# A change to a kernel

A Trainium2 kernel in raw Bass. Each change is traced through the code before it is run; then its result is given, and at the end why.

## The inputs

From the reference program:

~~~python
kernel_name = 'mk_seq_postln_d1_jaxref_r8_5776bb'
_drawn_inputs = setup_inputs
def setup_inputs(seed: int=0):
    np.random.seed(seed)
    _w = jnp.asarray
    def _L0_attn_setup():
        import jax, jax.numpy as jnp
        import numpy as np
        EMBED_DIM = 128
        VALUE_DIM = 256
        NUM_HEADS = 8
        KEY_DIM = EMBED_DIM // NUM_HEADS
        HEAD_DIM = VALUE_DIM // NUM_HEADS
        EPS = 1e-05
        B, S = (2, 256)
        def _xavier(k, shape, gain):
            a = gain * np.sqrt(6.0 / (shape[0] + shape[1]))
            return jax.random.uniform(k, shape, jnp.float32, -a, a)
        def _rel_pos(slen):
            lin = jnp.linspace(0.0, 1.0, KEY_DIM // 2)
            angle = jnp.repeat(1.0 / 10000.0 ** lin, 2)
            decay = jnp.log1p(-2.0 ** (-5.0 - jnp.arange(NUM_HEADS, dtype=jnp.float32)))
            idx = jnp.arange(slen, dtype=jnp.float32)
            sin = jnp.sin(idx[:, None] * angle[None, :])
            cos = jnp.cos(idx[:, None] * angle[None, :])
            diff = idx[:, None] - idx[None, :]
            m = jnp.where(diff[None] >= 0, jnp.exp(diff[None] * decay[:, None, None]), 0.0)
            m = m / jnp.sqrt(m.sum(-1, keepdims=True))
            return (sin, cos, m)
        def _rotate_every_two(x):
            x1 = x[..., ::2]
            x2 = x[..., 1::2]
            return jnp.stack((-x2, x1), axis=-1).reshape(x.shape)
        key = jax.random.key(seed)
        ks = jax.random.split(key, 6)
        g = 2.0 ** (-2.5)
        return {'x': jax.random.normal(ks[0], (B, S, EMBED_DIM), jnp.float32), 'wq': _xavier(ks[1], (EMBED_DIM, EMBED_DIM), g), 'wk': _xavier(ks[2], (EMBED_DIM, EMBED_DIM), g), 'wv': _xavier(ks[3], (EMBED_DIM, VALUE_DIM), g), 'wg': _xavier(ks[4], (EMBED_DIM, VALUE_DIM), g), 'wo': _xavier(ks[5], (VALUE_DIM, EMBED_DIM), 1.0)}
    _L0_attn_in = _L0_attn_setup()
    def _L0_ffn_setup():
        import jax, jax.numpy as jnp
        import numpy as np
        E = 8
        H = 128
        F = 128
        K = 2
        B, T = (2, 128)
        key = jax.random.key(seed)
        k1, k2, k3, k4 = jax.random.split(key, 4)
        return {'hidden_states': jax.random.normal(k1, (B, T, H), dtype=jnp.float32), 'router_weight': jax.random.normal(k2, (E, H), dtype=jnp.float32), 'gate_up_proj': jax.random.normal(k3, (E, 2 * F, H), dtype=jnp.float32), 'down_proj': jax.random.normal(k4, (E, H, F), dtype=jnp.float32)}
    _L0_ffn_in = _L0_ffn_setup()
    _d = {'L0_attn_x': _L0_attn_in['x'], 'L0_attn_wq': _L0_attn_in['wq'], 'L0_attn_wk': _L0_attn_in['wk'], 'L0_attn_wv': _L0_attn_in['wv'], 'L0_attn_wg': _L0_attn_in['wg'], 'L0_attn_wo': _L0_attn_in['wo'], 'L0_ffn_router_weight': _L0_ffn_in['router_weight'], 'L0_ffn_gate_up_proj': _L0_ffn_in['gate_up_proj'], 'L0_ffn_down_proj': _L0_ffn_in['down_proj']}
    _x0 = _d['L0_attn_x']
    _d['L0_attn_x'] = jax.random.normal(jax.random.fold_in(jax.random.key(seed), 1), (8, 1024, 128), dtype=_x0.dtype)
    del _x0
    return _d
def setup_inputs(seed=0):
    import zlib
    import numpy as np
    out = dict(_drawn_inputs(seed))
    spreads = {}
    factors = {}
    for name, (base, spread) in spreads.items():
        noise = np.random.default_rng([zlib.crc32(name.encode()), seed]).standard_normal(out[name].shape)
        drawn = base * np.exp(spread * noise) if base else spread * noise
        out[name] = jnp.asarray(drawn.astype(out[name].dtype))
    for name, factor in factors.items():
        out[name] = (out[name] * factor).astype(out[name].dtype)
    return out
~~~

## The kernel

This version passes the check below. Parts that the changes do not touch are left out, as marked.

~~~python
from contextlib import ExitStack
import numpy as np
import concourse.bass as bass
from concourse import mybir
F32 = mybir.dt.float32
F32R = mybir.dt.float32r
BF16 = mybir.dt.bfloat16
I32 = mybir.dt.int32
ALU = mybir.AluOpType
ACT = mybir.ActivationFunctionType
AX_X = mybir.AxisListType.X
ds = bass.ds
B, S, D = 8, 1024, 128
H, KD, HD = 8, 16, 32
V = H * HD
HA = HD + 1
E, F = 8, 128
P = 128
POS = S // P
PAIRS = POS // 2
NPAIR = B * PAIRS
GROUPS = NPAIR // 2
GT = 4 * P
NCH = B * POS
EPS = 1e-5
RSQRT_MAGIC = float(0x5F3759DF)
NEWTON_LINKS = 2 + 3 * 3 + 1
LN_STATS, LN_COMBINE, LN_APPLY = 4, 6, 4
C_ID, C_TRI, C_DECAY = 0, 128, 256
C_GAMMA = C_DECAY + H * HA
C_EVEN, C_ODD = C_GAMMA + 1, C_GAMMA + 2
C_GUARD = C_ODD + 1
C_IDX = C_GUARD + POS * H
C_SEL = C_IDX + E
C_END = C_SEL + E * P
def shape_constants():
# ... lines 37 to 62 left out
    for table in (np.cos(phase), np.sin(phase) * sign):
        q = np.tile(table, (1, H))
        k = (kscale[:, :, None] * table[:, None, :]).reshape(S, H * KD)
        both = np.concatenate([q, k], axis=1).reshape(POS, P, 2 * D)
        out.append(both.transpose(1, 0, 2).reshape(P, POS * 2 * D).astype(np.float32))
    return c, out[0], out[1]
def wait(eng, sem, value):
    if isinstance(value, int) and value <= 0:
        return
    eng.wait_ge(sem, value)
def within(n, end):
    return not isinstance(n, int) or 0 <= n < end
class Chain:
    def __init__(self, eng, sem, base):
        self.eng, self.sem, self.base, self.n = eng, sem, base, 0
# ... lines 78 to 80 left out
    def wait(self):
        wait(self.eng, self.sem, self.base + self.n)
# ... lines 83 to 97 left out
def layernorm_stats(dve, chain, rows, stats):
    for c, x in enumerate(rows):
        chain.step(dve.bn_stats(out=stats[:, c, :], in_=x))
# ... lines 101 to 110 left out
def layernorm_apply(dve, chain, rows, mv, r, outs):
    for c, x in enumerate(rows):
        chain.step(dve.tensor_scalar(outs[c], x, mv[:, c, 0:1], r[:, c:c + 1], ALU.subtract, ALU.mult))
def setup(nc, sb, sem, args, T):
    ld, done = sem("const_loaded"), sem("split_done")
    loads = [sem(f"weights_loaded{i}") for i in range(5)]
    T["experts_loaded"] = sem("experts_loaded")
    part, ones = sem("hi_part_done"), sem("ones_done")
    with nc.Block() as block:
        @block.sync
        def _(sp):
            sp.dma_start(T["consts"][:], args["consts"]).then_inc(ld, 16)
            sp.dma_start(T["wall"][:], args["wall"]).then_inc(loads[0], 16)
            sp.dma_start(T["rw"][:], args["rw"]).then_inc(loads[1], 16)
            sp.dma_start(T["wo"][:], args["wo"]).then_inc(loads[2], 16)
            sp.dma_start(T["cos"][:], args["cos"]).then_inc(loads[3], 16)
            sp.dma_start(T["sin"][:], args["sin"]).then_inc(loads[4], 16)
            sp.wait_ge(ld, 16)
            for s in loads:
                sp.wait_ge(s, 16)
            sp.dma_start(T["experts"][:, 0:E * 2 * F], args["gu"]).then_inc(T["experts_loaded"], 16)
            sp.dma_start(T["experts"][:, E * 2 * F:], args["dp"]).then_inc(T["experts_loaded"], 16)
        @block.scalar
        def _(act):
            act.wait_ge(loads[0], 16)
            act.activation(T["wall_hi"][:], T["wall"][:], ACT.Copy).then_inc(part, 1)
        @block.gpsimd
        def _(pool):
            for n in range(2):
                pool.memset(T["v32"][n][:, :, :, HD:HA], 1.0).then_inc(ones, 1)
                pool.memset(T["v_hi"][n][:, :, :, HD:HA], 1.0).then_inc(ones, 1)
                pool.memset(T["v_lo"][n][:, :, :, HD:HA], 0.0).then_inc(ones, 1)
            pool.memset(T["minus_half"][:], -0.5).then_inc(ones, 1)
            pool.wait_ge(ones, 7)
        @block.vector
        def _(dve):
            for n in ("rw_hi", "rw_lo"):
                dve.memset(T[n][:].bitcast(F32), 0.0).then_inc(done, 1)
            dve.wait_ge(loads[1], 16)
            dve.wait_ge(done, 2)
            dve.tensor_copy(T["rw_hi"][:, 0:E], T["rw"][:]).then_inc(done, 1)
            dve.wait_ge(done, 3)
            dve.tensor_tensor(T["rw_lo"][:, 0:E], T["rw"][:], T["rw_hi"][:, 0:E].bitcast(F32),
                              ALU.subtract).then_inc(done, 1)
            dve.wait_ge(part, 1)
            dve.tensor_tensor(T["wall_lo"][:], T["wall"][:], T["wall_hi"][:].bitcast(F32),
                              ALU.subtract).then_inc(done, 1)
            dve.wait_ge(ld, 16)
            dve.tensor_copy(T["sel"][:], T["consts"][0:2 * E, C_SEL:]).then_inc(done, 1)
            dve.wait_ge(done, 6)
def attention(nc, st, sb, ps, sem, args, T):
# ... lines 162 to 172 left out
    gate = [sb(f"gate{i}", [P, 4, V], F32) for i in range(2)]
    q32 = [sb(f"q32_{i}", [P, 2, P], F32) for i in range(2)]
    q_hi = [sb(f"q_hi{i}", [P, 2, 2, P], F32R) for i in range(2)]
    q_lo = [sb(f"q_lo{i}", [P, 2, 2, P], F32R) for i in range(2)]
# ... lines 177 to 196 left out
    ps_o, ps_vg, ps_qk, ps_t = ps("ps_o", [P, 4 * P]), ps("ps_vg", [P, 4 * P]), ps("ps_qk", [P, 4 * P]), ps("ps_t", [P, 4 * P])
# ... lines 198 to 201 left out
    rope_done, qktok_done, qkT_done = sem("rope_done"), sem("qktok_done"), sem("qkT_done")
    qkhi_done, qklo_done = sem("qkhi_done"), sem("qklo_done")
    v_done, vlo_done = sem("v_done"), sem("vlo_done")
    scores_done, s32_done = sem("scores_done"), sem("s32_done")
    shi_done, slo_done = sem("shi_done"), sem("slo_done")
    kv_done, kv_read, state_done = sem("kv_done"), sem("kv_read"), sem("state_done")
    o_done, osb_done, ms_done = sem("o_done"), sem("osb_done"), sem("ms_done")
    rms_chain, gate_done, gated_done = sem("rms_chain"), sem("gate_done"), sem("gated_done")
    gT_done, gT_read, wo_done = sem("gT_done"), sem("gT_read"), sem("wo_done")
# ... lines 211 to 214 left out
    RMS_SUM = 3
    RMS_LINKS = RMS_SUM + NEWTON_LINKS
    LN_LINKS = 1 + LN_STATS + LN_COMBINE + LN_APPLY
    def steps(eng, body):
        for pp in range(-2, PAIRS):
            body(0, pp)
        for pp in range(PAIRS):
            body(1, pp)
        with eng.Fori(2, B - 1) as b:
            for pp in range(PAIRS):
                body(b, pp)
        for pp in range(PAIRS):
            body(B - 1, pp)
        for pp in range(PAIRS + 1):
            body(B, pp)
    def tail(b, pp):
        g = 2 * b + pp // 2
        if pp % 2 == 0:
            return g - 1, g - 2, g - 3
        return g - 1, g - 2
    def kv_before(b, pp):
        return (POS - 1) * b + min(2 * max(pp, 0), POS - 1)
    with nc.Block() as block:
        @block.sync
        def _(sp):
            def body(b, pp):
                n = PAIRS * b + pp
                if within(n + 2, NPAIR):
                    i = pp % 2
                    wait(sp, xhi_done, n + 1)
                    wait(sp, xlo_done, n + 1)
                    sp.dma_start(xT[i][:], args["xT"][:, ds((n + 2) * 2 * P, 2 * P)]).then_inc(xT_loaded[i], 16)
                if within(n, NPAIR) and pp % 2 == 1:
                    g = 2 * b + pp // 2
                    wait(sp, ln_chain, LN_LINKS * (g - 2) + 1)
                    sp.dma_start(x_tok[pp // 2 % 2][:],
                                 args["x"][ds(g * GT, GT), :].rearrange("(c p) d -> p c d", p=P)
                                 ).then_inc(x_tok_loaded[pp // 2 % 2], 16)
            steps(sp, body)
        @block.tensor
        def _(pe):
            def three_pass(out, w_hi, w_lo, x_hi, x_lo, first=True, last=True):
                pe.matmul(out, w_hi, x_hi, start=first, stop=False)
                pe.matmul(out, w_hi, x_lo, start=False, stop=False)
                return pe.matmul(out, w_lo, x_hi, start=False, stop=last)
            def project_vg(n, i, c):
                x = slice(c * P, (c + 1) * P)
                three_pass(ps_vg[:], xT_hi[i][:, x], xT_lo[i][:, x], T["wall_hi"][:, 2 * D:],
                           T["wall_lo"][:, 2 * D:]).then_inc(vg_proj, 1)
            def tail_part(b, pp, part):
                if pp % 2 == 0:
                    g = tail(b, pp)[2]
                    if part == 0 and within(g, GROUPS):
                        pe.wait_ge(lgT_read, g + 1)
                        for c in range(4):
                            mm = pe.transpose(ps_t[:, c * P:(c + 1) * P], lgT[:, c * P:(c + 1) * P], ident)
                        mm.then_inc(lg_done, 1)
                    return
                g = tail(b, pp)[0]
                if not within(g, GROUPS):
                    return
                if part == 0:
                    pe.wait_ge(gated_done, g + 1)
                    wait(pe, h1hi_done, g)
                    wait(pe, h1lo_done, g)
                else:
                    pe.wait_ge(gT_read, 2 * g + 1)
                for k in range(4):
                    mm = pe.transpose(ps_t[:, k * P:(k + 1) * P],
                                      gated[:, 2 * part + k // 2, (k % 2) * P:(k % 2 + 1) * P], ident)
                mm.then_inc(gT_done, 1)
                if part == 1:
                    pe.wait_ge(gT_read, 2 * g + 2)
                    for c in range(4):
                        for k in range(2):
                            mm = pe.matmul(ps_t[:, c * P:(c + 1) * P], gT[:, c, k, :], T["wo"][:, k * D:(k + 1) * D],
                                           start=(k == 0), stop=(k == 1))
                    mm.then_inc(wo_done, 1)
            def body(b, pp):
                n = PAIRS * b + pp
                i, j = pp % 2, (pp + 1) % 2
                main, front = within(n, NPAIR), within(n + 1, NPAIR)
                ahead = within(n + 2, NPAIR)
                def update(c):
                    pos = 2 * pp + c
                    if pos < POS - 1:
                        wait(pe, kv_read, (POS - 1) * b + pos)
                        pe.matmul(ps_vg[:, 0:H * HA], qk_tok[i][:, c, D:2 * D],
                                  v32[i][:, c, :, :].rearrange("p h a -> p (h a)"),
                                  start=True, stop=True).then_inc(kv_done, 1)
                def values(c):
                    pos, m = 2 * pp + c, 2 * n + c
                    pe.wait_ge(vlo_done, m + 1)
                    wait(pe, osb_done, 2 * m)
                    for h in range(H):
                        if c == 0 and h % 2 == 0:
                            pe.wait_ge(shi_done, 4 * n + h // 2 + 1)
                            pe.wait_ge(slo_done, 4 * n + h // 2 + 1)
                        cols = slice((2 * c + h % 2) * P, (2 * c + h % 2 + 1) * P)
                        o = ps_o[:, h * HA:(h + 1) * HA]
                        for k, (s, v) in enumerate(((s_hi, v_hi), (s_hi, v_lo), (s_lo, v_hi))):
                            mm = pe.matmul(o, s[h // 2][:, cols], v[i][:, c, h, :], start=(h == 0 and k == 0),
                                           stop=(pos == 0), skip_group_check=True)
                    if pos:
                        if pos == 1:
                            pe.wait_ge(kv_read, (POS - 1) * b + 1)
                        else:
                            pe.wait_ge(state_done, (POS - 2) * b + pos - 1)
                        mm = pe.matmul(ps_o[:, 0:H * HA], q32[i][:, c, :], state[pos % 2][:],
                                       start=False, stop=True, skip_group_check=True)
                    mm.then_inc(o_done, 1)
                if main:
                    for g in range(4):
                        wait(pe, s32_done, 4 * (n - 1) + g + 1)
                        rows = slice(32 * g, 32 * g + 32)
                        for c in range(2):
                            mm = three_pass(ps_s[g][:, c * 2 * P:(c + 1) * 2 * P], k_hi[i][rows, c, :],
                                            k_lo[i][rows, c, :], q_hi[i][rows, c, :, :], q_lo[i][rows, c, :, :])
                        mm.then_inc(scores_done, 1)
                if front:
                    pe.wait_ge(qktok_done, n + 2)
                    for k in range(4):
                        mm = pe.transpose(ps_qk[:, k * P:(k + 1) * P],
                                          qk_tok[j][:, k % 2, (k // 2) * D:(k // 2 + 1) * D], ident)
                    mm.then_inc(qkT_done, 1)
                    pe.wait_ge(v_done, 6 * (n + 1) + 3)
                    project_vg(n + 1, j, 1)
                if pp % 2 == 0:
                    _, summed, routed = tail(b, pp)
                    if within(routed, GROUPS):
                        pe.wait_ge(h1hi_done, routed + 1)
                        pe.wait_ge(h1lo_done, routed + 1)
                        if within(summed, GROUPS):
                            pe.wait_ge(ln_chain, LN_LINKS * summed + 1)
                        at = ds(routed * GT, GT)
                        three_pass(ps_t[:], T["rw_hi"][:], T["rw_lo"][:], T["h1T_hi"][:, at],
                                   T["h1T_lo"][:, at]).then_inc(lgT_done, 1)
                else:
                    g = tail(b, pp)[1]
                    if within(g, GROUPS):
                        pe.wait_ge(ln_chain, LN_LINKS * (g + 1))
                        wait(pe, lg_read, g)
                        for c in range(4):
                            mm = pe.transpose(ps_t[:, c * P:(c + 1) * P], h1[:, c, :], ident)
                        mm.then_inc(h1T_done, 1)
                if front and main:
                    pe.wait_ge(v_done, 6 * (n + 2))
                if main:
                    update(0)
                if ahead:
                    pe.wait_ge(xhi_done, n + 3)
                    pe.wait_ge(xlo_done, n + 3)
                    wait(pe, qkhi_done, 4 * (n + 2))
                    wait(pe, qklo_done, 3 * (n + 2))
                    for c in range(2):
                        x = slice(c * P, (c + 1) * P)
                        mm = three_pass(ps_qk[:, c * 2 * D:(c + 1) * 2 * D], xT_hi[i][:, x], xT_lo[i][:, x],
                                        T["wall_hi"][:, 0:2 * D], T["wall_lo"][:, 0:2 * D])
                    mm.then_inc(qk_proj, 1)
                if main:
                    update(1)
                    values(0)
                if ahead:
                    wait(pe, v_done, 6 * (n + 2))
                    wait(pe, kv_read, kv_before(b, pp + 1))
                    project_vg(n + 2, i, 0)
                tail_part(b, pp, 0)
                if main:
                    values(1)
                tail_part(b, pp, 1)
            steps(pe, body)
        @block.scalar
        def _(act):
            def read_vg(b, pp, j, c):
                n = PAIRS * b + pp
                act.wait_ge(vg_proj, 2 * (n + 1) + c + 1)
                if c == 0:
                    wait(act, o_done, 2 * n)
                    wait(act, vlo_done, 2 * n)
                v = ps_vg[:, 0:V].rearrange("p (h d) -> p h d", d=HD)
                act.activation(v32[j][:, c, :, 0:HD], v, ACT.Copy).then_inc(v_done, 1)
                act.activation(v_hi[j][:, c, :, 0:HD], v, ACT.Copy).then_inc(v_done, 1)
                wait(act, gate_done, 2 * b + (pp + 1) // 2 - 1)
                act.activation(gate[(pp + 1) // 2 % 2][:, 2 * j + c, :], ps_vg[:, V:2 * V], ACT.Silu
                               ).then_inc(v_done, 1)
            def tail_part(b, pp, part):
                g = tail(b, pp)[2 if pp % 2 == 0 else 0]
                if not within(g, GROUPS):
                    return
                if pp % 2 == 1:
                    if part == 0:
                        wait(act, wo_done, g)
                    act.wait_ge(gT_done, 2 * g + part + 1)
                    act.activation(gT[:, 2 * part:2 * part + 2, :, :],
                                   ps_t[:].rearrange("p (c k i) -> p c k i", c=2, k=2), ACT.Copy
                                   ).then_inc(gT_read, 1)
                elif part == 0:
                    act.wait_ge(lg_done, g + 1)
                    act.activation(T["logits"][:, ds(g * 4 * E, 4 * E)].rearrange("p (c e) -> p c e", e=E),
                                   ps_t[:].rearrange("p (c e) -> p c e", e=P)[:, :, 0:E], ACT.Copy).then_inc(lg_read, 1)
            def body(b, pp):
                n = PAIRS * b + pp
                i, j = pp % 2, (pp + 1) % 2
                main, front = within(n, NPAIR), within(n + 1, NPAIR)
                if front:
                    read_vg(b, pp, j, 0)
                if within(n + 2, NPAIR):
                    act.wait_ge(xT_loaded[i], 16 * (2 * b + (pp + 2) // 2 + 1))
                    wait(act, vg_proj, 2 * (n + 1))
                    wait(act, xlo_done, n + 1)
                    act.activation(xT_hi[i][:], xT[i][:], ACT.Copy).then_inc(xhi_done, 1)
                if main:
                    wait(act, o_done, 2 * n)
                    for g in range(4):
                        act.wait_ge(s32_done, 4 * n + g + 1)
                        act.activation(s_hi[g][:], s32[g][:], ACT.Copy).then_inc(shi_done, 1)
                if front:
                    act.wait_ge(qkT_done, n + 2)
                    q = ps_qk[:, 0:2 * P].rearrange("p (c i) -> p c i", c=2)
                    k = ps_qk[:, 2 * P:].rearrange("p (c i) -> p c i", c=2)
                    act.activation(q32[j][:], q, ACT.Copy).then_inc(qkhi_done, 1)
                    for par in range(2):
                        act.activation(q_hi[j][:, :, par, :], q, ACT.Copy, scale=par_mask[par]).then_inc(qkhi_done, 1)
                    act.activation(k_hi[j][:], k, ACT.Copy).then_inc(qkhi_done, 1)
                if front:
                    read_vg(b, pp, j, 1)
                g = tail(b, pp)[2 if pp % 2 == 0 else 1]
                if pp % 2 == 0 and within(g, GROUPS):
                    act.wait_ge(lgT_done, g + 1)
                    wait(act, lg_done, g)
                    act.activation(lgT[:], ps_t[:], ACT.Copy).then_inc(lgT_read, 1)
                if pp % 2 == 1 and within(g, GROUPS):
                    act.wait_ge(h1T_done, g + 1)
                    act.activation(T["h1T_hi"][:, ds(g * GT, GT)], ps_t[:], ACT.Copy).then_inc(h1hi_done, 1)
                if main:
                    if pp % 2 == 0:
                        wait(act, gated_done, 2 * b + pp // 2 - 1)
                    for c in range(2):
                        m = 2 * n + c
                        act.wait_ge(o_done, m + 1)
                        o = ps_o[:, 0:H * HA].rearrange("p (h a) -> p h a", a=HA)
                        act.activation(o_sb[pp // 2 % 2][:, 2 * i + c, :, :], o, ACT.Copy).then_inc(osb_done, 1)
                        wait(act, ms_done, m - 1)
                        act.activation(o_sq[c][:], o[:, :, 0:HD], ACT.Square).then_inc(osb_done, 1)
                        tail_part(b, pp, c)
                if not main:
                    tail_part(b, pp, 0)
                    tail_part(b, pp, 1)
            steps(act, body)
        @block.gpsimd
        def _(pool):
            def v_lower(n, j, c):
                pool.wait_ge(v_done, 6 * (n + 1) + 3 * c + 2)
                pool.tensor_tensor(v_lo[j][:, c, :, 0:HD], v32[j][:, c, :, 0:HD], v_hi[j][:, c, :, 0:HD],
                                   ALU.subtract).then_inc(vlo_done, 1)
            def body(b, pp):
                n = PAIRS * b + pp
                i, j = pp % 2, (pp + 1) % 2
                main, front = within(n, NPAIR), within(n + 1, NPAIR)
                if within(n + 2, NPAIR):
                    pool.wait_ge(xhi_done, n + 3)
                    pool.tensor_tensor(xT_lo[i][:], xT[i][:], xT_hi[i][:].bitcast(F32), ALU.subtract
                                       ).then_inc(xlo_done, 1)
                if main:
                    wait(pool, o_done, 2 * n)
                    for g in range(4):
                        pool.wait_ge(shi_done, 4 * n + g + 1)
                        pool.tensor_tensor(s_lo[g][:], s32[g][:], s_hi[g][:], ALU.subtract).then_inc(slo_done, 1)
                if front:
                    v_lower(n, j, 0)
                    v_lower(n, j, 1)
                if within(n + 2, NPAIR):
                    pool.wait_ge(rope_done, 2 * (n + 3))
                    wait(pool, kv_done, kv_before(b, pp + 1))
                    pool.tensor_tensor(qk_tok[i][:].rearrange("p c d -> p (c d)"), rot_a[:], rot_b[:], ALU.add
                                       ).then_inc(qktok_done, 1)
                if pp % 2 == 0:
                    g, summed, _ = tail(b, pp)
                    if within(g, GROUPS):
                        pool.wait_ge(rms_chain, RMS_LINKS * (g + 1))
                        pool.wait_ge(v_done, 6 * 2 * (g + 1))
                        wait(pool, gT_done, 2 * g)
                        r = rms_r[:].rearrange("p (h o) -> p h o", o=1).broadcast_to([P, 4 * H, HD])
                        by_head = "p c (h d) -> p (c h) d"
                        pool.tensor_tensor(gated[:].rearrange(by_head, d=HD),
                                           gate[(pp // 2 - 1) % 2][:].rearrange(by_head, d=HD), r, ALU.mult
                                           ).then_inc(gate_done, 1)
                    if within(summed, GROUPS):
                        pool.wait_ge(ln_chain, LN_LINKS * (summed + 1) - LN_APPLY)
                        pool.tensor_tensor(ln_r[:], ln_v[:], T["minus_half"][:], ALU.pow).then_inc(ln_r_done, 1)
            steps(pool, body)
        @block.vector
        def _(dve):
            def body(b, pp):
                n = PAIRS * b + pp
                i, j = pp % 2, (pp + 1) % 2
                main, front = within(n, NPAIR), within(n + 1, NPAIR)
                even = pp % 2 == 0
                rooted, summed = (tail(b, pp)[0], tail(b, pp)[1]) if even else (-1, -1)
                gating, applied = (-1, -1) if even else tail(b, pp)
                newton = Chain(dve, rms_chain, RMS_LINKS * rooted + RMS_SUM)
                def newton_link():
                    if not within(rooted, GROUPS) or newton.n == NEWTON_LINKS:
                        return
                    if newton.n == 1:
                        wait(dve, gate_done, rooted)
                    newton.wait()
                    newton.step(newton_rsqrt(dve, newton.n, rms_v[:], rms_r[:], rms_t[:], float(HD) ** 0.5))
                newton_link()
                if main:
                    for g in range(4):
                        newton_link()
                        dve.wait_ge(scores_done, 4 * n + g + 1)
                        wait(dve, slo_done, 4 * (n - 1) + g + 1)
                        dve.tensor_tensor(s32[g][:].rearrange("p (r i) -> p r i", i=P),
                                          ps_s[g][:].rearrange("p (r i) -> p r i", i=P), tri, ALU.mult
                                          ).then_inc(s32_done, 1)
                rows = [resid[:, c, :] for c in range(4)]
                if within(summed, GROUPS):
                    ln = Chain(dve, ln_chain, LN_LINKS * summed)
                    ln.wait()
                    dve.wait_ge(wo_done, summed + 1)
                    dve.wait_ge(x_tok_loaded[pp // 2 % 2], 16 * (b + pp // 2 // 2))
                    ln.step(dve.tensor_tensor(resid[:].rearrange("p c d -> p (c d)"), ps_t[:],
                                              x_tok[pp // 2 % 2][:].rearrange("p c d -> p (c d)"), ALU.add))
                    newton_link()
                    ln.wait()
                    layernorm_stats(dve, ln, rows, ln_st)
                if within(applied, GROUPS):
                    ln = Chain(dve, ln_chain, LN_LINKS * (applied + 1) - LN_APPLY)
                    ln.wait()
                    dve.wait_ge(ln_r_done, applied + 1)
                    wait(dve, h1T_done, applied)
                    layernorm_apply(dve, ln, rows, ln_mv, ln_r, [h1[:, c, :] for c in range(4)])
                newton_link()
                if front:
                    dve.wait_ge(qkhi_done, 4 * (n + 2))
                    q = ps_qk[:, 0:2 * P].rearrange("p (c i) -> p c i", c=2)
                    k = ps_qk[:, 2 * P:].rearrange("p (c i) -> p c i", c=2)
                    for par in range(2):
                        dve.scalar_tensor_tensor(out=q_lo[j][:, :, par, :], in0=q, scalar=par_mask[par],
                                                 in1=q_hi[j][:, :, par, :].bitcast(F32), op0=ALU.mult,
                                                 op1=ALU.subtract).then_inc(qklo_done, 1)
                        newton_link()
                    dve.tensor_tensor(k_lo[j][:], k, k_hi[j][:].bitcast(F32), ALU.subtract).then_inc(qklo_done, 1)
                if within(summed, GROUPS):
                    wait(dve, ln_r_done, summed)
                    layernorm_combine(dve, Chain(dve, ln_chain, LN_LINKS * summed + 1 + LN_STATS), ln_st, ln_mv,
                                      ln_v, ln_t)
                if within(applied, GROUPS):
                    dve.wait_ge(h1hi_done, applied + 1)
                    at = ds(applied * GT, GT)
                    dve.tensor_tensor(T["h1T_lo"][:, at], ps_t[:], T["h1T_hi"][:, at].bitcast(F32), ALU.subtract
                                      ).then_inc(h1lo_done, 1)
                def state_update(c):
                    pos, m = 2 * pp + c, 2 * n + c
                    newton_link()
                    if pos < POS - 1:
                        dve.wait_ge(kv_done, (POS - 1) * b + pos + 1)
                        wait(dve, o_done, m)
                        wait(dve, state_done, (POS - 2) * b + max(pos - 1, 0))
                        out = state[1] if pos == 0 else kv_masked
                        dve.tensor_tensor(out[:], ps_vg[:, 0:H * HA], con[:, C_DECAY:C_GAMMA], ALU.mult
                                          ).then_inc(kv_read, 1)
                        newton_link()
                        if pos:
                            dve.wait_ge(kv_read, (POS - 1) * b + pos + 1)
                            dve.scalar_tensor_tensor(out=state[(pos + 1) % 2][:], in0=state[pos % 2][:],
                                                     scalar=con[:, C_GAMMA:C_GAMMA + 1], in1=kv_masked[:],
                                                     op0=ALU.mult, op1=ALU.add).then_inc(state_done, 1)
                if main:
                    state_update(0)
                if within(n + 2, NPAIR):
                    dve.wait_ge(qk_proj, n + 3)
                    wait(dve, qktok_done, n + 2)
                    at = slice((pp + 2) % PAIRS * 4 * D, ((pp + 2) % PAIRS + 1) * 4 * D)
                    two = "p (d t) -> p d t"
                    dve.tensor_tensor(rot_a[:], ps_qk[:], T["cos"][:, at], ALU.mult).then_inc(rope_done, 1)
                    newton_link()
                    dve.tensor_tensor(rot_b[:].rearrange(two, t=2), ps_qk[:].rearrange(two, t=2)[:, :, ::-1],
                                      T["sin"][:, at].rearrange(two, t=2), ALU.mult).then_inc(rope_done, 1)
                if within(gating, GROUPS):
                    dve.wait_ge(gate_done, gating + 1)
                    gv = gated[:].rearrange("p c (h d) -> p c h d", d=HD)
                    dve.tensor_tensor(gv, o_sb[(pp // 2 - 1) % 2][:, :, :, 0:HD], gv, ALU.mult
                                      ).then_inc(gated_done, 1)
                if main:
                    state_update(1)
                    for c in range(2):
                        newton_link()
                        dve.wait_ge(osb_done, 2 * (2 * n + c + 1))
                        dve.tensor_reduce(o_ms[pp // 2 % 2][:, 2 * i + c, :], o_sq[c][:], AX_X, ALU.add
                                          ).then_inc(ms_done, 1)
                if within(rooted, GROUPS):
                    while newton.n < NEWTON_LINKS:
                        newton_link()
                if main and not even:
                    g = 2 * b + pp // 2
                    link = Chain(dve, rms_chain, RMS_LINKS * g)
                    link.wait()
                    dve.wait_ge(ms_done, 4 * (g + 1))
                    v = rms_v[:].rearrange("p (c h) -> p c h", h=H)
                    total = o_sb[pp // 2 % 2][:, :, :, HD]
                    guard = con[:, C_GUARD + pp // 2 * 4 * H:C_GUARD + (pp // 2 + 1) * 4 * H]
                    link(dve.scalar_tensor_tensor(out=v, in0=total, scalar=HD * EPS, in1=total,
                                                  op0=ALU.mult, op1=ALU.mult))
                    link(dve.tensor_tensor(rms_v[:], rms_v[:], guard, ALU.max))
                    link.step(dve.tensor_tensor(v, v, o_ms[pp // 2 % 2][:], ALU.add))
            steps(dve, body)
def routing(nc, sb, ps, sem, T):
    W = NCH * E
    lg = T["logits"]
    con = T["consts"]
    by = "p (n e) -> p n e"
    hot1, hot2, tmp, left = (sb(n, [P, W], F32) for n in ("hot1", "hot2", "tmp", "left"))
    top1, top2, at, gap, ratio, den, w1, w2 = (sb(n, [P, NCH], F32) for n in (
        "top1", "top2", "at", "gap", "ratio", "den", "w1", "w2"))
    wts = sb("wts", [P, W], F32)
    parts = sb("parts", [P, NCH, 2 * E], F32R)
    banks = [ps(f"ps_w{n}", [2 * E, GT]) for n in range(8)]
    chain, exp_done, parts_done = sem("routing_chain"), sem("exp_done"), sem("parts_done")
    tr_done, read_even, read_odd = sem("weights_transposed"), sem("read_even"), sem("read_odd")
    ehi, elo = sem("experts_hi_done"), sem("experts_lo_done")
    idx = con[:, C_IDX:C_IDX + E].rearrange("p (o e) -> p o e", o=1).broadcast_to([P, NCH, E])
    def each(col):
        return col[:].rearrange("p (n o) -> p n o", o=1).broadcast_to([P, NCH, E])
    def table(t):
        return t[:].rearrange(by, e=E)
    QUARTER = E * 3 * F // 4
    with nc.Block() as block:
        @block.vector
        def _(dve):
            link = Chain(dve, chain, 0)
            scores = lg
            for top, hot in ((top1, hot1), (top2, hot2)):
                link(dve.tensor_reduce(top[:], table(scores), AX_X, ALU.max))
                link(dve.tensor_tensor(table(tmp), table(scores), each(top), ALU.is_equal))
                link(dve.tensor_tensor(table(tmp), table(tmp), idx, ALU.mult))
                link(dve.tensor_reduce(at[:], table(tmp), AX_X, ALU.max))
                link(dve.tensor_tensor(table(hot), idx, each(at), ALU.is_equal))
                if top is top1:
                    link(dve.scalar_tensor_tensor(out=left[:], in0=hot[:], scalar=-3.0e38, in1=lg[:],
                                                  op0=ALU.mult, op1=ALU.add))
                    scores = left
            link(dve.tensor_tensor(gap[:], top2[:], top1[:], ALU.subtract))
            dve.wait_ge(exp_done, 1)
            link(dve.tensor_scalar(den[:], ratio[:], 1.0, None, ALU.add))
            link(dve.reciprocal(w1[:], den[:]))
            link(dve.tensor_tensor(w2[:], ratio[:], w1[:], ALU.mult))
            link(dve.tensor_tensor(table(hot1), table(hot1), each(w1), ALU.mult))
            link(dve.tensor_tensor(table(hot2), table(hot2), each(w2), ALU.mult))
            link(dve.tensor_tensor(wts[:], hot1[:], hot2[:], ALU.add))
            link(dve.tensor_copy(parts[:, :, 0:E], table(wts)))
            dve.tensor_tensor(parts[:, :, E:2 * E], table(wts), parts[:, :, 0:E].bitcast(F32), ALU.subtract
                              ).then_inc(parts_done, 1)
            for g in range(1, GROUPS, 2):
                dve.wait_ge(tr_done, g + 1)
                dve.tensor_copy(T["wT"][:, g * GT:(g + 1) * GT], banks[g % 8][:]).then_inc(read_odd, 1)
            dve.wait_ge(read_odd, GROUPS // 2)
        @block.scalar
        def _(act):
            act.wait_ge(T["experts_loaded"], 32)
            for n in range(4):
                part = slice(n * QUARTER, (n + 1) * QUARTER)
                act.activation(T["experts_hi"][:, part], T["experts"][:, part], ACT.Copy).then_inc(ehi, 1)
            act.wait_ge(chain, 12)
            act.activation(ratio[:], gap[:], ACT.Exp).then_inc(exp_done, 1)
            for g in range(0, GROUPS, 2):
                act.wait_ge(tr_done, g + 1)
                act.activation(T["wT"][:, g * GT:(g + 1) * GT], banks[g % 8][:], ACT.Copy).then_inc(read_even, 1)
            act.wait_ge(read_even, GROUPS // 2)
        @block.gpsimd
        def _(pool):
            for n in range(4):
                part = slice(n * QUARTER, (n + 1) * QUARTER)
                pool.wait_ge(ehi, n + 1)
                pool.tensor_tensor(T["experts_lo"][:, part], T["experts"][:, part],
                                   T["experts_hi"][:, part].bitcast(F32), ALU.subtract).then_inc(elo, 1)
            pool.wait_ge(elo, 4)
        @block.tensor
        def _(pe):
            pe.wait_ge(parts_done, 1)
            for g in range(GROUPS):
                wait(pe, read_odd if g % 2 else read_even, (g - 8) // 2 + 1)
                for c in range(4):
                    mm = pe.transpose(banks[g % 8][:, c * P:(c + 1) * P], parts[:, 4 * g + c, :].bitcast(F32),
                                      con[:, C_ID:C_ID + P])
                mm.then_inc(tr_done, 1)
def experts(nc, sb, ps, sem, args, T):
# ... lines 704 to 726 left out
    LN_LINKS = LN_STATS + LN_COMBINE + LN_APPLY
    ROUND = 2 * E
    TURNS = GROUPS // 2
    STEPS = GROUPS * E
    def steps(eng, body, ahead):
        for k in range(-ahead, ROUND):
            body(0, k)
        with eng.Fori(1, TURNS - 1) as t:
            for k in range(ROUND):
                body(t, k)
        for k in range(ROUND):
            body(TURNS - 1, k)
        for k in range(6):
            body(TURNS, k)
    with nc.Block() as block:
        @block.tensor
        def _(pe):
            def three_pass(out, w_hi, w_lo, x_hi, x_lo, first=True, last=True):
                pe.matmul(out, w_hi, x_hi, start=first, stop=False)
                pe.matmul(out, w_lo, x_hi, start=False, stop=False)
                return pe.matmul(out, w_hi, x_lo, start=False, stop=last)
            def body(t, k):
                n = ROUND * t + k
                if within(n + 2, STEPS):
                    e, i = (k + 2) % E, k % 2
                    at = ds((2 * t + (k + 2) // E) * GT, GT)
                    hi, lo = T["experts_hi"], T["experts_lo"]
                    xh, xl = T["h1T_hi"][:, at], T["h1T_lo"][:, at]
                    g = slice(e * 2 * F, e * 2 * F + F)
                    u = slice(e * 2 * F + F, (e + 1) * 2 * F)
                    wait(pe, silu_done, n + 1)
                    wait(pe, wsb_done, n + 1)
                    three_pass(ps_gate[i][:], hi[:, g], lo[:, g], xh, xl).then_inc(gate_mm, 1)
                    pe.matmul(ps_w[i][:], T["sel"][:, e * P:(e + 1) * P], T["wT"][:, at], start=True, stop=True
                              ).then_inc(w_mm, 1)
                    wait(pe, uw_done, n + 1)
                    three_pass(ps_up[i][:], hi[:, u], lo[:, u], xh, xl).then_inc(up_mm, 1)
                if within(n - 1, STEPS):
                    e, i = (k - 1) % E, (k - 1) % 2
                    w = slice(E * 2 * F + e * D, E * 2 * F + (e + 1) * D)
                    pe.wait_ge(alo_done, n)
                    pe.matmul(ps_acc[(k - 1) // E % 2][:], T["experts_hi"][:, w], a_lo[i][:], start=False,
                              stop=(e == E - 1)).then_inc(down_mm, 1)
                if within(n, STEPS):
                    e, i = k % E, k % 2
                    w = slice(E * 2 * F + e * D, E * 2 * F + (e + 1) * D)
                    acc = ps_acc[k // E % 2][:]
                    pe.wait_ge(ahi_done, n + 1)
                    if e == 0:
                        wait(pe, ztok_done, 2 * t + k // E - 1)
                    hi, lo = T["experts_hi"], T["experts_lo"]
                    pe.matmul(acc, hi[:, w], a_hi[i][:], start=(e == 0), stop=False)
                    pe.matmul(acc, lo[:, w], a_hi[i][:], start=False, stop=False)
                done = 2 * t + k // E - 1
                if k % E == 2 and within(done, GROUPS):
                    pe.wait_ge(z_done, done + 1)
                    bank = ps_acc[(k // E - 1) % 2]
                    for c in range(4):
                        mm = pe.transpose(bank[:, c * P:(c + 1) * P], z[:, c * P:(c + 1) * P], ident)
                    mm.then_inc(zT_done, 1)
            steps(pe, body, 2)
        @block.scalar
        def _(act):
            def body(t, k):
                n = ROUND * t + k
                if within(n + 1, STEPS):
                    i = (k + 1) % 2
                    act.wait_ge(gate_mm, n + 2)
                    wait(act, a_done, n)
                    act.activation(act_s[i][:], ps_gate[i][:], ACT.Silu).then_inc(silu_done, 1)
                    act.wait_ge(w_mm, n + 2)
                    wait(act, uw_done, n)
                    act.activation(w_sb[i][:], ps_w[i][:], ACT.Copy).then_inc(wsb_done, 1)
                if within(n, STEPS):
                    i = k % 2
                    act.wait_ge(a_done, n + 1)
                    wait(act, down_mm, n - 1)
                    act.activation(a_hi[i][:], a32[i][:], ACT.Copy).then_inc(ahi_done, 1)
                done = 2 * t + k // E - 1
                if k % E == 2 and within(done, GROUPS):
                    act.wait_ge(zT_done, done + 1)
                    wait(act, ln_chain, LN_LINKS * done)
                    act.activation(z_tok[:], ps_acc[(k // E - 1) % 2][:], ACT.Copy).then_inc(ztok_done, 1)
            steps(act, body, 1)
        @block.gpsimd
        def _(pool):
            def body(t, k):
                n = ROUND * t + k
                if within(n, STEPS):
                    i = k % 2
                    pool.wait_ge(ahi_done, n + 1)
                    wait(pool, down_mm, n - 1)
                    pool.tensor_tensor(a_lo[i][:], a32[i][:], a_hi[i][:].bitcast(F32), ALU.subtract
                                       ).then_inc(alo_done, 1)
                done = 2 * t + k // E - 1
                if k % E == 4 and within(done, GROUPS):
                    pool.wait_ge(ln_chain, LN_LINKS * done + LN_STATS + LN_COMBINE)
                    pool.tensor_tensor(ln_r[:], ln_v[:], T["minus_half"][:], ALU.pow).then_inc(ln_r_done, 1)
            steps(pool, body, 0)
        @block.vector
        def _(dve):
            def body(t, k):
                n = ROUND * t + k
                if within(n, STEPS):
                    i = k % 2
                    dve.wait_ge(wsb_done, n + 1)
                    dve.wait_ge(up_mm, n + 1)
                    wait(dve, a_done, n)
                    dve.tensor_tensor(uw[:], w_sb[i][:], ps_up[i][:], ALU.mult).then_inc(uw_done, 1)
                    dve.wait_ge(uw_done, n + 1)
                    dve.wait_ge(silu_done, n + 1)
                    wait(dve, alo_done, n - 1)
                    dve.tensor_tensor(a32[i][:], act_s[i][:], uw[:], ALU.mult).then_inc(a_done, 1)
                done, i = 2 * t + k // E - 1, (k // E - 1) % 2
                if k % E == 1 and within(done, GROUPS):
                    at = ds(done * GT, GT)
                    dve.wait_ge(down_mm, E * (done + 1))
                    wait(dve, z_done, done)
                    dve.tensor_tensor(z1[:], ps_acc[i][:], T["h1T_hi"][:, at].bitcast(F32), ALU.add
                                      ).then_inc(z1_done, 1)
                    dve.wait_ge(z1_done, done + 1)
                    wait(dve, zT_done, done)
                    dve.tensor_tensor(z[:], z1[:], T["h1T_lo"][:, at].bitcast(F32), ALU.add).then_inc(z_done, 1)
                rows = [z_tok[:, c * P:(c + 1) * P] for c in range(4)]
                if k % E == 3 and within(done, GROUPS):
                    dve.wait_ge(ztok_done, done + 1)
                    layernorm_stats(dve, Chain(dve, ln_chain, LN_LINKS * done), rows, ln_st)
                if k % E == 4 and within(done, GROUPS):
                    wait(dve, ln_r_done, done)
                    layernorm_combine(dve, Chain(dve, ln_chain, LN_LINKS * done + LN_STATS), ln_st, ln_mv,
                                      ln_v, ln_t)
                if k % E == 5 and within(done, GROUPS):
                    dve.wait_ge(ln_chain, LN_LINKS * done + LN_STATS + LN_COMBINE)
                    dve.wait_ge(ln_r_done, done + 1)
                    wait(dve, stored[i], 16 * (t + (k // E - 1) // 2))
                    layernorm_apply(dve, Chain(dve, ln_chain, LN_LINKS * done + LN_STATS + LN_COMBINE), rows,
                                    ln_mv, ln_r, [y[i][:, c, :] for c in range(4)])
            steps(dve, body, 0)
        @block.sync
        def _(sp):
            def store(g, i):
                sp.wait_ge(ln_chain, LN_LINKS * (g + 1))
                sp.dma_start(args["out"][ds(g * GT, GT), :].rearrange("(c p) d -> p c d", p=P), y[i][:]
                             ).then_inc(stored[i], 16)
            with sp.Fori(0, TURNS) as t:
                for i in range(2):
                    store(2 * t + i, i)
            for i in range(2):
                sp.wait_ge(stored[i], 16 * TURNS)
def build(nc, args):
    T = {}
    with ExitStack() as keep:
        def pool_of(stack):
            def sb(name, shape, dt):
                return stack.enter_context(nc.sbuf_tensor(name, shape, dt))
            def ps(name, shape):
                return stack.enter_context(nc.psum_tensor(name, shape, F32))
            return sb, ps
        def sem(name):
            return keep.enter_context(nc.semaphore(name))
# ... lines 887 to 914 left out
def kernel(**inputs):
# ... lines 916 to 931 left out
    args = {n: nc.dram_tensor(f"in_{n}", v.shape, mybir.dt.from_np(v.dtype), kind="ExternalInput").ap()
            for n, v in arrays.items()}
    args["out"] = nc.dram_tensor("out_y", (B * S, D), F32, kind="ExternalOutput").ap()
# ... lines 935 to 938 left out
~~~

## The check

Each version is built for the chip and then run in the instruction-level simulator with its race detector on. The run must end, and the outputs must be finite and agree with the reference within bounds. A version can fail by a data race, a semaphore race, a deadlock, NaN or inf, wrong values, a read of memory that it has not written, or a refusal by the build. The simulator fills memory that was never written with NaN and refuses most reads of bytes that still belong to an earlier tile.

## Change 1, to the kernel above

~~~diff
--- before.py
+++ after.py
@@ -283,7 +283,9 @@
                     mm = pe.transpose(ps_t[:, k * P:(k + 1) * P],
                                       gated[:, 2 * part + k // 2, (k % 2) * P:(k % 2 + 1) * P], ident)
                 mm.then_inc(gT_done, 1)
-                if part == 1:
+            def project_out(b, pp):
+                g = tail(b, pp)[0]
+                if within(g, GROUPS):
                     pe.wait_ge(gT_read, 2 * g + 2)
                     for c in range(4):
                         for k in range(2):
@@ -323,8 +325,21 @@
                         mm = pe.matmul(ps_o[:, 0:H * HA], q32[i][:, c, :], state[pos % 2][:],
                                        start=False, stop=True, skip_group_check=True)
                     mm.then_inc(o_done, 1)
-                if main:
+                def first_vg():
+                    if ahead:
+                        wait(pe, v_done, 6 * (n + 2))
+                        wait(pe, kv_read, kv_before(b, pp + 1))
+                        project_vg(n + 2, i, 0)
+                def second_vg():
+                    if front:
+                        pe.wait_ge(v_done, 6 * (n + 1) + 3)
+                        project_vg(n + 1, j, 1)
+                if not main:
+                    second_vg()
+                else:
                     for g in range(4):
+                        if g == 2:
+                            second_vg()
                         wait(pe, s32_done, 4 * (n - 1) + g + 1)
                         rows = slice(32 * g, 32 * g + 32)
                         for c in range(2):
@@ -337,8 +352,6 @@
                         mm = pe.transpose(ps_qk[:, k * P:(k + 1) * P],
                                           qk_tok[j][:, k % 2, (k // 2) * D:(k // 2 + 1) * D], ident)
                     mm.then_inc(qkT_done, 1)
-                    pe.wait_ge(v_done, 6 * (n + 1) + 3)
-                    project_vg(n + 1, j, 1)
                 if pp % 2 == 0:
                     _, summed, routed = tail(b, pp)
                     if within(routed, GROUPS):
@@ -374,14 +387,15 @@
                 if main:
                     update(1)
                     values(0)
-                if ahead:
-                    wait(pe, v_done, 6 * (n + 2))
-                    wait(pe, kv_read, kv_before(b, pp + 1))
-                    project_vg(n + 2, i, 0)
+                if pp % 2 == 0:
+                    first_vg()
                 tail_part(b, pp, 0)
                 if main:
                     values(1)
-                tail_part(b, pp, 1)
+                if pp % 2 == 1:
+                    tail_part(b, pp, 1)
+                    first_vg()
+                    project_out(b, pp)
             steps(pe, body)
         @block.scalar
         def _(act):
@@ -426,17 +440,19 @@
                 if main:
                     wait(act, o_done, 2 * n)
                     for g in range(4):
+                        if g == 2 and front:
+                            read_vg(b, pp, j, 1)
                         act.wait_ge(s32_done, 4 * n + g + 1)
                         act.activation(s_hi[g][:], s32[g][:], ACT.Copy).then_inc(shi_done, 1)
                 if front:
                     act.wait_ge(qkT_done, n + 2)
                     q = ps_qk[:, 0:2 * P].rearrange("p (c i) -> p c i", c=2)
                     k = ps_qk[:, 2 * P:].rearrange("p (c i) -> p c i", c=2)
-                    act.activation(q32[j][:], q, ACT.Copy).then_inc(qkhi_done, 1)
                     for par in range(2):
                         act.activation(q_hi[j][:, :, par, :], q, ACT.Copy, scale=par_mask[par]).then_inc(qkhi_done, 1)
                     act.activation(k_hi[j][:], k, ACT.Copy).then_inc(qkhi_done, 1)
-                if front:
+                    act.activation(q32[j][:], q, ACT.Copy).then_inc(qkhi_done, 1)
+                if front and not main:
                     read_vg(b, pp, j, 1)
                 g = tail(b, pp)[2 if pp % 2 == 0 else 1]
                 if pp % 2 == 0 and within(g, GROUPS):
@@ -548,14 +564,15 @@
                     layernorm_apply(dve, ln, rows, ln_mv, ln_r, [h1[:, c, :] for c in range(4)])
                 newton_link()
                 if front:
-                    dve.wait_ge(qkhi_done, 4 * (n + 2))
                     q = ps_qk[:, 0:2 * P].rearrange("p (c i) -> p c i", c=2)
                     k = ps_qk[:, 2 * P:].rearrange("p (c i) -> p c i", c=2)
                     for par in range(2):
+                        dve.wait_ge(qkhi_done, 4 * (n + 1) + par + 1)
                         dve.scalar_tensor_tensor(out=q_lo[j][:, :, par, :], in0=q, scalar=par_mask[par],
                                                  in1=q_hi[j][:, :, par, :].bitcast(F32), op0=ALU.mult,
                                                  op1=ALU.subtract).then_inc(qklo_done, 1)
                         newton_link()
+                    dve.wait_ge(qkhi_done, 4 * (n + 1) + 3)
                     dve.tensor_tensor(k_lo[j][:], k, k_hi[j][:].bitcast(F32), ALU.subtract).then_inc(qklo_done, 1)
                 if within(summed, GROUPS):
                     wait(dve, ln_r_done, summed)
@@ -571,7 +588,8 @@
                     newton_link()
                     if pos < POS - 1:
                         dve.wait_ge(kv_done, (POS - 1) * b + pos + 1)
-                        wait(dve, o_done, m)
+                        if pos == 0:
+                            wait(dve, o_done, m)
                         wait(dve, state_done, (POS - 2) * b + max(pos - 1, 0))
                         out = state[1] if pos == 0 else kv_masked
                         dve.tensor_tensor(out[:], ps_vg[:, 0:H * HA], con[:, C_DECAY:C_GAMMA], ALU.mult
@@ -579,6 +597,7 @@
                         newton_link()
                         if pos:
                             dve.wait_ge(kv_read, (POS - 1) * b + pos + 1)
+                            wait(dve, o_done, m)
                             dve.scalar_tensor_tensor(out=state[(pos + 1) % 2][:], in0=state[pos % 2][:],
                                                      scalar=con[:, C_GAMMA:C_GAMMA + 1], in1=kv_masked[:],
                                                      op0=ALU.mult, op1=ALU.add).then_inc(state_done, 1)
~~~

### Trace

1. Hunks in order.
 - PE: the `wo` matmuls leave `tail_part` for `project_out` (`ps_t`, `gT_read`, `wo_done`).
 - PE: `first_vg` and `second_vg` are defined; the second runs between score groups 1 and 2 (`ps_vg`, `v_done`, `vg_proj`).
 - PE: the old second projection after the `qkT_done` transposes goes.
 - PE: on odd `pp`, `first_vg` follows `tail_part(b, pp, 1)`, then `project_out`.
 - ACT: `read_vg(b, pp, j, 1)` moves between `s_hi` copies 1 and 2; `q32` becomes the last of four `qkhi_done` steps.
 - DVE: `q_lo` and `k_lo` wait on `qkhi_done` step by step (`ps_qk`).
 - DVE: for `pos > 0`, the `o_done` wait moves to the state write.

2. `project_out`: is work lost or run for the wrong group? It is called only for odd `pp`, where `tail(b, pp)[0]` is the group that `tail_part` uses. At b=8, pp=1, g=15 runs; at pp=3, g=16 is refused by `within`. Even calls of `tail_part(b, pp, 1)` returned without work, so dropping them loses nothing. The matmuls still follow `pe.wait_ge(gT_read, 2 * g + 2)`, so ACT has left `ps_t`. DVE still waits on `wo_done`.

3. `second_vg` and `ps_vg`. At n=-1 PE takes the `not main` branch, waits `v_done >= 3`, and projects pair 0 chunk 1. ACT raised 3 through `read_vg(..., 0)` and reads chunk 1 after the qk copies. At n=5, PE issues scores 0 and 1, waits `v_done >= 39`, and projects pair 6 chunk 1. ACT's chunk-0 read raised 36 to 39, its last step being the gate read of `ps_vg`. At n=31 `front` is false on both engines. The bank is free each time.

4. Is there a cycle at the new ACT position? At n=5 ACT needs `vg_proj >= 14` before `s_hi[2]`. PE reaches that after two score groups, needing `s32_done >= 22` from the previous body and `v_done >= 39` from ACT's earlier lines. DVE needs `scores_done` for groups 2 and 3, which PE issues next without needing ACT's remaining copies. The gate wait is the one chunk 0 already met. The order progresses.

5. Buffers of the moved `read_vg`: `v32[j]` and `v_hi[j]` last held pair n-1. Chunk 0 waited on `o_done >= 2n` and `vlo_done >= 2n` earlier in the same ACT body, covering both chunks. `update(0)` still has `pe.wait_ge(v_done, 6 * (n + 2))` before it overwrites `ps_vg`.

6. `first_vg`, odd body n=5 (b=1, pp=1): it waits `v_done >= 42` and `kv_read >= 7+4 = 11`. DVE's `state_update(1)` supplies 11 after `update(1)`, already issued. Preceding `tail_part` 1 waits `gT_read >= 2g+1`, which ACT supplies after `o_done` of `values(0)`. Then `project_out` needs `gT_read >= 2g+2`, from ACT's part 1, which depends on `values(1)` and the part 1 transposes, both earlier on PE. At n=-2 the waits are zero; at n=30 and 31 `ahead` is false. No engine waits on something behind itself.

7. Did moving `v_done` earlier remove ordering for the operands of the last pair? At n=30 `ahead` is false, so PE skips the explicit `qkhi_done` and `qklo_done` waits. Formerly `v_done >= 192` followed the qk copies on ACT; now it precedes them. However, `update(1)` at b=7, pp=2 waits `kv_read >= 54`. DVE issues that after `q_lo` and `k_lo`, whose waits reach `4 * (n + 1) + 3`, so `q_hi` and `k_hi` are complete. For `q32`, the fourth step, body 31's `values(0)` waits `osb_done >= 124`; those ACT copies follow `q32` in ACT's FIFO queue. Those counts close the gap.

8. State hunk: at `pos > 0`, `kv_masked` is written before the `o_done` wait. Its former reader is DVE's previous state step, covered by `state_done`. The output `state[(pos + 1) % 2]` was read by `values(pos-1)`, covered by `wait(dve, o_done, m)` just before the write. At `pos == 0`, `out` is `state[1]` and the wait remains ahead. `ps_vg` is ordered by `kv_done` and `kv_read`.

9. `qkhi_done` counts: for n=5 the base is 24. ACT raises 25 (`q_hi` 0), 26 (`q_hi` 1), 27 (`k_hi`), 28 (`q32`). DVE waits 25, 26, then 27, so each SBUF operand is ready. PE's next write of `ps_qk` waits 28 and `qklo_done >= 21`, so write against read is ordered. `q32[j]` is overwritten only after ACT's `o_done >= 2n`.

10. What orders the two engines' reads of `ps_qk`? After count 25, ACT may run `act.activation(q_hi[j][:, :, 1, :], ...)` on `q`, while DVE runs `scalar_tensor_tensor` with `in0=q`. After 27, ACT's moved `q32` copy and DVE's `k_lo` subtraction both read `ps_qk`. `ps_qk` is `[P, 4 * P]` fp32, 2048 bytes: one bank, all four quadrants. The removed line waited `4 * (n + 2)` = 28, placing every DVE read after every ACT read. No printed wait in either engine now separates them.

11. Does reading on both sides make it harmless? The Trainium skill's PSUM page states that different engines on one bank and quadrant collide, with ScalarE-read against VectorE-read measured to raise `PSUM_COLLISION`, and readers mostly get wrong data. Disjoint columns do not help. This is a PSUM bank conflict by that rule, first possible at n=-1 on pair 0. A plain byte-level race test would not object to two reads; the printed lines do not decide how the check treats them.

12. Legality: the new orders use existing operands on the same engines; no new buffer or space. `Chain.step`, `newton_rsqrt` and `layernorm_combine` are left out or partly so, but are unchanged.

13. Weighing: the moved projections, operand readiness and state writes are closed by named waits. What stands open is the ACT/DVE overlap on the `ps_qk` bank, created by the finer `qkhi_done` waits and met in the first front body. The forecast is a PSUM bank conflict, with real doubt over whether the detector reports reads against reads; if not, the values should be right.

Verdict before the run: it fails with a data race (chance of passing: 45 in 100).

### Result

The version failed with a data race.

~~~text
PsumBankConflict: PSUM bank conflict (core 0): DVE READ(ps_qk) and the earlier Activation READ(ps_qk) both use PSUM bank 6, partitions 0-31, and nothing orders them: the earlier instruction is Activation instruction #10 and engine DVE is only synchronized with Activation instructions through #7.
Prior Instruction I-2686 : ACT Activation out=[dt.float32@q32_0_set:[[256, 128], [1, 256]]] in=[dt.float32@ps_qk_set:[[512, 128], [1, 256]], 0, 1, 0] func=ActivationFunctionType.Copy  update:S[qkhi_done]++1
Current Instruction I-3991 : DVE TensorScalarPtr wait:S[qkhi_done]>=1 out=[dt.float32r@q_lo0_set:[[512, 128], [256, 2], [1, 128]]] in=[dt.float32@ps_qk_set:[[512, 128], [1, 256]], dt.float32@consts_set+521:[[1619, 128], [1, 1]], dt.float32@q_hi0_set:[[512, 128], [256, 2], [1, 128]]] op0=AluOpType.mult reverse0=False op1=AluOpType.subtract reverse1=False apply_transpose=False is_tensor_scalar_addr=False is_scalar_tensor_tensor=True is_tensor_tensor_scan=False negate_second_output=False  update:S[qklo_done]++1
~~~

## Trying a fix

Step 10 found this fault: `wait:S[qkhi_done]>=1` is its first `q_lo` wait at n=-1, the prior instruction is the `q32` copy, and both read `ps_qk`, bank 6. Both finer waits need replacing by the full count before the first DVE read.

~~~diff
--- before.py
+++ after.py
@@ -567,11 +567,10 @@
                     q = ps_qk[:, 0:2 * P].rearrange("p (c i) -> p c i", c=2)
                     k = ps_qk[:, 2 * P:].rearrange("p (c i) -> p c i", c=2)
+                    dve.wait_ge(qkhi_done, 4 * (n + 2))
                     for par in range(2):
-                        dve.wait_ge(qkhi_done, 4 * (n + 1) + par + 1)
                         dve.scalar_tensor_tensor(out=q_lo[j][:, :, par, :], in0=q, scalar=par_mask[par],
                                                  in1=q_hi[j][:, :, par, :].bitcast(F32), op0=ALU.mult,
                                                  op1=ALU.subtract).then_inc(qklo_done, 1)
                         newton_link()
-                    dve.wait_ge(qkhi_done, 4 * (n + 1) + 3)
                     dve.tensor_tensor(k_lo[j][:], k, k_hi[j][:].bitcast(F32), ALU.subtract).then_inc(qklo_done, 1)
                 if within(summed, GROUPS):
~~~

At n=-1 DVE now waits for 4, so all four ACT reads of `ps_qk` precede its `q_lo` and `k_lo` reads; `k_lo` follows in DVE order. ACT reaches `q32` without needing those DVE results, so no cycle appears. The moved projections, `project_out` and the state write keep their waits. The remaining risk is a later fault in those parts, since the first run stopped in the first front body. Chance of passing: 89 in 100.

The patched version passed the check.

The run confirms that waiting for all four ACT copies of `ps_qk` cures the fault in the check; the patched version was not run on a chip. The order is needed, because every one of those copies reads the bank that DVE reads. It gives up the finer `q_lo` and `k_lo` waits, so putting `q32` last no longer lets DVE start earlier. No run tested each of the other hunks alone.

## Why change 1 failed

The deciding rule, from the Trainium skill's PSUM page, is that two engines in one bank and quadrant need ordering, even when both only read. Before the change `dve.wait_ge(qkhi_done, 4 * (n + 2))` gave it.

A chip would be harmed too whenever the reads overlap: the page reports `PSUM_COLLISION` for ScalarE-read with VectorE-read, with mostly wrong data. This kernel was not run on one.

The trace in hindsight. The forecast before the first run was right, and by the real cause: steps 10 and 11 decided it and hold.

Step 4 is false in "needing `s32_done >= 22` from the previous body". At n=5, `4 * (n - 1) + g + 1` gives 17 and 18 for groups 0 and 1; 22 would belong to pair 5 itself. Its conclusion survives.

The result settles the doubt of steps 11 and 13: the checker does object to two reads. The patched version keeps the moved projections and the later `o_done` wait, and it passes with them in place. Steps 10 and 11 rested on no left-out line.

To carry over. When one wait for a whole group of copies is split into a wait per operand, check whether it also kept two engines' reads of one PSUM bank apart; operand readiness alone does not order read against read.
